# A change to a kernel

A Trainium2 kernel in raw Bass. Each change is traced through the code before it is run; then its result is given, and at the end why.

## The inputs

The reference program's inputs, by name, type and shape:

~~~text
x: float32 [6250, 128]
src: int32 [106250]
dst: int32 [106250]
edge_weight: float32 [106250]
L0_gnn_W1: float32 [257, 128]
L0_gnn_b1: float32 [128]
L0_gnn_W2: float32 [128, 128]
L0_gnn_b2: float32 [128]
L0_gnn_U1: float32 [256, 128]
L0_gnn_c1: float32 [128]
L0_gnn_U2: float32 [128, 128]
L0_gnn_c2: float32 [128]
L1_gnn_factors: float32 [6250, 128]
L1_gnn_Wm: float32 [256, 128]
L1_gnn_bm: float32 [128]
L1_gnn_Wc: float32 [256, 128]
L1_gnn_bc: float32 [128]
L2_gnn_W: float32 [4, 128, 32]
L2_gnn_a_l: float32 [4, 32]
L2_gnn_a_r: float32 [4, 32]
L3_gnn_W_in: float32 [2, 128, 128]
L3_gnn_W_out: float32 [2, 128, 128]
~~~

## The kernel

This version passes the check below. Parts that the changes do not touch are left out, as marked.

~~~python
from contextlib import ExitStack
import concourse.bass as bass
from concourse import mybir
P = 128
E = 106250
N = 6250
F = 128
HEADS = 4
HID = F // HEADS
EB = 512
CT = EB // P
NB = -(-E // EB)
NB += -NB % CT
EP = NB * EB
T = EP // P
TC = -(-T // P)
TL = T - (TC - 1) * P
TQ = 8
PP = T // TQ
EVEN = PP // 16 * 16
assert T % TQ == 0 and 96 == EVEN < PP <= P
NG = -(-N // EB)
NT = NG * CT
NP = NT * P
NR = -(-N // P)
CLEARED = (0, 16, 32)
GROUP_TILES = [min(CT, NR - g * CT) for g in range(NG)]
SLOTS = 4
RING = 8
STRETCH = 8
START_TURN = 6
DEEP = 4
assert NB % (2 * STRETCH) == 0 and STRETCH * CT * 4 == P
BIG = 3.0e38
LN_EPS = 1e-5
ALU = mybir.AluOpType
ACT = mybir.ActivationFunctionType
# ... lines 38 to 64 left out
def gnn_program(nc, a, out):
    ctx = ExitStack()
    def sb(name, shape, dt=F32):
        return ctx.enter_context(nc.sbuf_tensor(name, shape, dt))
    def ps(name):
        return ctx.enter_context(nc.psum_tensor(name, [P, EB], F32))
    def sem(name):
        return ctx.enter_context(nc.semaphore(name))
    def dram(name, shape, dt=F32):
        return nc.dram_tensor(name, shape, dt, kind="Internal").ap()
    with ctx:
# ... lines 76 to 123 left out
        RT = STRETCH * CT
        NS = NB // STRETCH
# ... lines 126 to 142 left out
        ones_row = sb("ones_row", [1, P], BF16)
        bank = [ps(f"bank{k}") for k in range(8)]
        agg, aggT, y_nm, prod = recv[0:2], scan, recv[2:4], [sb(f"prod{s}", [P, EB]) for s in range(2)]
        xT_new, recv_o = den, same
        firsts = x_new
        v_done = sem("v_done")
        a_done = sem("a_done")
        node_got = [sem(f"node_got{g}") for g in range(NG)]
        scattered = [sem(f"scattered{s}") for s in range(2)]
        firsts_got = sem("firsts_got")
        n_gath_free = sem("n_gath_free"); e_kept = sem("e_kept"); n_rows_kept = sem("n_rows_kept")
        n_agg = sem("n_agg")
        n_agg_free = sem("n_agg_free")
        n_agg_turned = sem("n_agg_turned")
        n_aggT = sem("n_aggT")
        n_hid_ps = sem("n_hid_ps")
        n_hid = sem("n_hid")
        n_rows_ps = sem("n_rows_ps")
        n_rows_free = sem("n_rows_free")
        n_var = sem("n_var")
        n_std = sem("n_std")
        n_scale = sem("n_scale"); n_y_free = sem("n_y_free")
        n_x = sem("n_x")
        n_x_turned_a = sem("n_x_turned_a")
        n_x_turned_v = sem("n_x_turned_v")
        n_x_bank_free = sem("n_x_bank_free")
        n_xT_new = sem("n_xT_new")
        n_tab_ps = sem("n_tab_ps")
        n_recv_ps = sem("n_recv_ps")
        n_bank_free = {b: sem(f"n_bank{b}_free") for b in (3, 5, 7)}
        n_heads = sem("n_heads")
        n_tab = sem("n_tab")
        n_recv = sem("n_recv")
        n_recv_sc = sem("n_recv_sc"); n_recv_all = sem("n_recv_all")
        n_stored = [sem(f"n_stored{s}") for s in range(2)]
        n_recv_stored = [sem(f"n_recv_stored{s}") for s in range(2)]
        n_scat_all = sem("n_scat_all")
        n_first_out = sem("n_first_out")
        n_load = sem("n_load"); n_load_ready = sem("n_load_ready")
        out_done = sem("out_done"); cleared = sem("cleared")
        gathered = [sem(f"gathered{s}") for s in range(RING)]
        e_gath_free = sem("e_gath_free")
        factor_out = [sem(f"factor_out{s}") for s in range(RING)]
        recv_in = [sem(f"recv_in{s}") for s in range(SLOTS)]
        meta_in = [sem(f"meta_in{s}") for s in range(SLOTS)]
        e_recv_free = sem("e_recv_free")
        e_meta_free = sem("e_meta_free")
        e_same = sem("e_same"); e_same_free = sem("e_same_free")
        e_pre = sem("e_pre"); e_pre_free = sem("e_pre_free")
        e_hid = sem("e_hid"); e_hid_free = sem("e_hid_free")
        e_msg = sem("e_msg"); e_msg_free = sem("e_msg_free")
        e_scan = sem("e_scan"); e_scan_free = sem("e_scan_free")
        e_back = sem("e_back"); e_back_free = sem("e_back_free")
        e_rows = sem("e_rows")
        stored = [sem(f"stored{s}") for s in range(SLOTS)]
        t_cb_free = sem("t_cb_free"); t_gath_free = sem("t_gath_free")
        e_go = sem("e_go"); e_go_free = sem("e_go_free")
        over_cleared = sem("over_cleared"); over_made = sem("over_made")
        def part(q, s, unroll, n):
            lo = q * (unroll * n) + s * n
            return slice(lo, lo + n) if isinstance(q, int) else bass.ds(lo, n)
        with ExitStack() as pctx:
            def psb(name, shape, dt=F32):
                return pctx.enter_context(nc.sbuf_tensor(name, shape, dt))
            used = {"gath": 0, "x": 0}
            def carve(where, shape, dt=F32):
                n = shape[0] * (shape[1] if len(shape) > 1 else 1)
                words = n // {BF16: 2, U8: 4}.get(dt, 1)
                flat = gath_all[:, :, :, :].rearrange("p s c f -> p (s c f)") if where == "gath" else x_nm[:, :, :].rearrange("p t f -> p (t f)")
                t = flat[:, used[where]:used[where] + words]
                used[where] += words
                t = t if dt == F32 else t.bitcast(dt)
                return t.rearrange("p (a b) -> p a b", b=shape[1]) if len(shape) > 1 else t
# ... lines 216 to 246 left out
            def psem(name):
                return pctx.enter_context(nc.semaphore(name))
# ... lines 249 to 260 left out
            fac_stored = [psem(f"fac_stored{s}") for s in range(SLOTS)]
            run = TQ * P
            left = E - (PP - 1) * run
            def flat(t):
                return t.rearrange("p c k -> p (c k)")
            with nc.Block() as block:
                @block.sync
                def _(sp):
                    sp.wait_ge(filled, 3)
                    sp.sem_inc(filled, -3)
                    for lo, hi in ((0, EVEN), (EVEN, PP - 1)):
                        sp.dma_start(flat(dst_r)[lo:hi, :], a["dst"][lo * run:hi * run].rearrange("(p k) -> p k", k=run)).then_inc(loaded, 16)
                    sp.dma_start(flat(dst_r)[PP - 1:PP, 0:left], a["dst"][E - left:E].rearrange("(p k) -> p k", p=1)).then_inc(loaded, 16)
                    with nc.allow_non_contiguous_dma("one word of each tile"):
                        for lo, hi in ((0, EVEN), (EVEN, PP - 1)):
                            sp.dma_start(prev_r[lo + 1:hi + 1, :], a["dst"][lo * run:hi * run].rearrange("(p k) -> p k", k=run)[:, run - 1:run]).then_inc(loaded, 16)
                    for lo, hi in ((0, EVEN), (EVEN, PP - 1)):
                        sp.dma_start(flat(src_r)[lo:hi, :], a["src"][lo * run:hi * run].rearrange("(p k) -> p k", k=run)).then_inc(loaded, 16)
                    sp.dma_start(flat(src_r)[PP - 1:PP, 0:left], a["src"][E - left:E].rearrange("(p k) -> p k", p=1)).then_inc(loaded, 16)
                    with nc.allow_non_contiguous_dma("one word of each tile"):
# ... lines 281 to 314 left out
                    for lo, hi in ((0, EVEN), (EVEN, PP)):
                        for m, r in enumerate((goes, bar, first_b)):
                            sp.dma_start(meta_d[m, :].rearrange("(p k) -> p k", k=run)[lo:hi, :], flat(r)[lo:hi, :]).then_inc(written, 16)
                        sp.dma_start(last_first_d[0, :].rearrange("(p c) -> p c", c=TQ)[lo:hi, :], lasts_b[lo:hi, :]).then_inc(written, 16)
                    sp.dma_start(weight_d[0:1, E:EP], zeros[0:1, 0:EP - E]).then_inc(written, 16)
# ... lines 320 to 326 left out
                    for lo, hi in ((0, EVEN), (EVEN, N - whole * P)):
                        sp.dma_start(x_nm[lo:hi, whole, :], a["x"][whole * P + lo:whole * P + hi, :]).then_inc(n_load, 16)
                    for free, n in ((n_agg_free, 2), (n_rows_free, 2), (n_x_bank_free, 1), (n_bank_free[7], 1), (n_bank_free[5], 1), (n_bank_free[3], 1),
                                    (e_gath_free, RING), (e_recv_free, SLOTS), (e_meta_free, SLOTS), (e_same_free, 2), (e_go_free, 2),
                                    (e_pre_free, 2), (e_hid_free, 2), (e_msg_free, 2), (e_scan_free, 2), (e_back_free, 2),
# ... lines 332 to 396 left out
                def _(pool):
                    pool.memset(flat(dst_r)[96:P, :], N).then_inc(filled, 1)
                    pool.wait_ge(filled, 1)
                    pool.memset(flat(src_r)[96:P, :], 0).then_inc(filled, 1)
                    pool.wait_ge(filled, 2)
                    pool.memset(first_dst[:, :], N).then_inc(p_done, 1)
                    pool.memset(last_dst[:, :], N).then_inc(p_done, 1)
                    pool.memset(prev_r[:, :], -1).then_inc(p_done, 1)
                    pool.memset(ident[:, :], 0.0).then_inc(p_done, 1)
                    pool.memset(eps[:, :], LN_EPS).then_inc(p_done, 1)
                    pool.memset(over_head[:, :], 0.0).then_inc(p_done, 1)
                    pool.memset(tail[:, :], float(EP)).then_inc(p_done, 1)
                    pool.iota(node_i[:, :], pattern=[[P, NT]], base=0, channel_multiplier=1).then_inc(p_done, 1)
                    pool.iota(count_i[:, :], pattern=[[1, P]], base=0, channel_multiplier=0).then_inc(p_done, 1)
                    pool.iota(ahead_i[:, :], pattern=[[-1, P]], base=0, channel_multiplier=1).then_inc(p_done, 1)
                    pool.memset(below_all[:, :], 1.0).then_inc(p_done, 1)
                    pool.wait_ge(p_done, 11)
                    pool.sem_inc(p_done, -11)
                    pool.sem_inc(counted, 1)
                    pool.sem_inc(filled, 1)
                    pool.affine_select(out=ident[:, :], in_=ident[:, :], compare_op=ALU.not_equal, fill=1.0, base=0,
                                       pattern=[[-1, P]], channel_multiplier=1).then_inc(ident_done, 1)
                    pool.affine_select(out=over_head[:, :], in_=over_head[:, :], compare_op=ALU.not_equal, fill=1.0, base=0,
                                       pattern=[[-1, RT * HEADS], [0, HID]], channel_multiplier=1).then_inc(ident_done, 1)
                    pool.affine_select(out=below_all[:, :], in_=below_all[:, :], compare_op=ALU.is_gt, fill=0.0, base=0,
                                       pattern=[[1, NT]], channel_multiplier=-1).then_inc(ident_done, 1)
                    pool.wait_ge(dst_written, 32)
                    pool.sem_inc(dst_written, -32)
                    pool.wait_ge(tiles_ready, 1)
                    pool.sem_inc(tiles_ready, -1)
                    for g in range(4):
                        for t in range(quarter[g], quarter[g + 1]):
                            pool.indirect_dma_start(out=found[:, t, :], out_offset=None, in_=dst_d[:, :],
                                                    in_offset=bass.IndirectOffsetOnAxis(ap=tiles_i[:, t:t + 1], axis=0)).then_inc(found_in[g], 16)
                @block.vector
                def _(v):
# ... lines 433 to 486 left out
                    v.sem_inc(tiles_ready, 1)
                    v.tensor_tensor(flat(goes)[0:PP, 1:run], flat(dst_f)[0:PP, 1:run], flat(dst_f)[0:PP, 0:run - 1], ALU.is_equal).then_inc(v_done, 1)
                    v.tensor_tensor(flat(goes)[0:PP, 0:1], flat(dst_f)[0:PP, 0:1], prev_f[0:PP, :], ALU.is_equal).then_inc(v_done, 1)
                    v.wait_ge(v_done, 2)
# ... lines 491 to 494 left out
                    chain(v.tensor_tensor_scan(flat(span_f)[0:PP, :], flat(begins)[0:PP, :], flat(begins)[0:PP, :], 0.0, ALU.mult, ALU.add))
                    chain(v.tensor_scalar(flat(ends)[0:PP, 0:run - 1], flat(begins)[0:PP, 1:run], -1.0, 1.0, ALU.mult, ALU.add))
                    chain(v.memset(ends[0:PP, :, P - 1:P], 1.0))
                    chain(v.tensor_tensor(begins[0:PP, :, :], span_f[0:PP, :, :], count_k[0:PP, :].unsqueeze(1).to_broadcast([PP, TQ, P]), ALU.is_equal))
# ... lines 499 to 657 left out
        def node_phase(k):
# ... lines 659 to 685 left out
            def nodes(q, s):
                return slice(tiles(q, s).start * P, tiles(q, s).stop * P)
            def gpsimd(pool):
                def gather(q, s):
                    g = 2 * q + s
                    if g == 0 or g - 1 in checked:
                        upto = min([c for c in checked if c >= g], default=NG - 1)
                        pool.wait_ge(e_kept, pool.value_load(need[0:1, upto:upto + 1], min_val=1, max_val=NB) if upto < NG - 1 else NB)
                        pool.sem_inc(n_rows_kept, 1)
                    if k == 3:
                        pool.wait_ge(t_gath_free, 1)
                        pool.sem_inc(t_gath_free, -1)
                    elif g >= len(ring):
                        pool.wait_ge(n_gath_free, 1)
                        pool.sem_inc(n_gath_free, -1)
                    for c in range(GROUP_TILES[g]):
                        t = g * CT + c
                        pool.indirect_dma_start(out=ring[g % len(ring)][:, c, 0:width], out_offset=None, in_=from_d[:, :],
                                                in_offset=bass.IndirectOffsetOnAxis(ap=end_i[:, t:t + 1], axis=0)).then_inc(node_got[g], 16)
                def scatter(q, s):
                    pool.wait_ge(n_recv_sc, 1)
                    pool.sem_inc(n_recv_sc, -1)
                    for c in range(GROUP_TILES[2 * q + s]):
                        t = (2 * q + s) * CT + c
                        pool.indirect_dma_start(out=(first_score_d if k == 2 else first_d)[:, :],
                                                out_offset=bass.IndirectOffsetOnAxis(ap=(start_i if k == 2 else close_i)[:, t:t + 1], axis=0),
                                                in_=(score_o if k == 2 else recv_o)[s][:, c, :], in_offset=None).then_inc(scattered[s], 16)
                work = [(0, gather)] * gathers + [({1: 8, 2: NG - 1}.get(k, 0), scatter)] * makes_recv
                if work:
                    straight(NG, 2, *work)
                if k == 1:
                    for s in range(RING):
                        pool.wait_ge(factor_out[s], 16)
                        pool.sem_inc(factor_out[s], -16)
                if makes_recv:
                    pool.wait_ge(n_recv_all, 1)
                    pool.sem_inc(n_recv_all, -1)
                    for c in range(TC):
                        pool.indirect_dma_start(out=first_scores[:, c, :] if k == 2 else firsts[c // CT][:, c % CT, :], out_offset=None, in_=(score_d if k == 2 else recv_d)[:, :],
                                                in_offset=bass.IndirectOffsetOnAxis(ap=(first_dst if k == 2 else last_dst)[:, c:c + 1], axis=0)).then_inc(firsts_got, 16)
                if gathers:
                    pool.sem_inc(e_kept, -NB)
                    pool.sem_inc(n_rows_kept, -1 - len(checked))
# ... lines 729 to 773 left out
            def vector(v):
# ... lines 775 to 778 left out
                def tiled(t, w):
                    return t[:, 0:w * F].rearrange("p (t f) -> p t f", f=F)
# ... lines 781 to 861 left out
                    x = x_nm[:, tiles(q, s), :]
                    v.wait_ge(n_x_turned_v, 1)
                    v.sem_inc(n_x_turned_v, -1)
                    chain(v.tensor_tensor(x, x, c2[:, :].unsqueeze(1).to_broadcast([P, GROUP_TILES[2 * q + s], F]), ALU.add))
                def receivers(q, s):
                    w = GROUP_TILES[2 * q + s]
                    if q > 0:
                        v.wait_ge(n_recv_stored[s], 16)
                        v.sem_inc(n_recv_stored[s], -16)
                        v.wait_ge(scattered[s], q * (16 * CT) + 16 * tiles_of[s] * scattered_before)
                    if k != 2:
                        v.wait_ge(n_recv_ps, 1)
                        v.sem_inc(n_recv_ps, -1)
                        chain(v.tensor_copy(recv_o[s][:, 0:w, :], tiled(bank[recv_bank], w)))
                        v.sem_inc(n_bank_free[recv_bank], 1)
                    else:
                        v.wait_ge(n_heads, 1)
                        v.sem_inc(n_heads, -1)
                        v.wait_ge(n_recv_ps, 1)
                        v.sem_inc(n_recv_ps, -1)
                        e = bank[recv_bank][:, 0:2 * w * HEADS].rearrange("p (t m h) -> p m t h", t=w, m=2)
                        v.tensor_copy(rows[s][:, 0:w, F:F + HEADS], e[:, 0, :, :]).then_inc(v_done, 1)
                        v.tensor_copy(score_o[s][:, 0:w, :], e[:, 1, :, :]).then_inc(v_done, 1)
                        v.wait_ge(v_done, 2)
                        v.sem_inc(v_done, -2)
                        v.sem_inc(n_bank_free[recv_bank], 1)
                        v.sem_inc(n_tab, 1)
                    v.sem_inc(n_recv, 1)
                    v.sem_inc(n_recv_sc, 1)
                work = [(new + 3, receivers)] * makes_recv + [(new + 3, add_c2)] * (k == 0) + [(late + 1, normalize)] * norm + [(late, update), (0, aggregate)] * gathers
                straight(NG, 2, *work)
                if k in (3, 4):
                    for s in range(2):
                        left = (NG + 1 - s) // 2 if k == 3 else 1
                        v.wait_ge(n_stored[s], 16 * left)
                        v.sem_inc(n_stored[s], -16 * left)
                if makes_recv:
                    for s in range(2):
                        v.wait_ge(n_recv_stored[s], 16)
                        v.sem_inc(n_recv_stored[s], -16)
                    v.sem_inc(n_recv_all, 1)
            def scalar(act):
                def chain(ins):
                    ins.then_inc(a_done, 1)
                    act.wait_ge(a_done, 1)
                    act.sem_inc(a_done, -1)
                def keep_aggT(q, s):
                    n = GROUP_TILES[2 * q + s] * P
                    act.wait_ge(n_agg_turned, 1)
                    act.sem_inc(n_agg_turned, -1)
                    act.sem_inc(n_agg_free, 1)
                    act.activation(aggT[s][:, 0:n], agg_ps[s][:, 0:n], ACT.Copy).then_inc(n_aggT, 1)
                def hidden(q, s):
                    n = GROUP_TILES[2 * q + s] * P
                    act.wait_ge(n_hid_ps, 1)
                    act.sem_inc(n_hid_ps, -1)
                    if k == 5:
                        chain(act.activation(hid[s][:, 0:n], hid_ps[:, 0:n], ACT.Copy))
                    elif k == 4:
                        chain(act.activation(hid[s][:, 0:n], hid_ps[:, 0:n], ACT.Relu))
                        chain(act.activation(xT[:, nodes(q, s)], hid_ps[:, 0:n], ACT.Relu))
                    else:
                        chain(act.activation(hid[s][:, 0:n], hid_ps[:, 0:n], ACT.Relu, bias=(c1 if k == 1 else bc)[:, 0:1]))
                    act.sem_inc(n_hid, 1)
                def deviation(q, s):
                    w = GROUP_TILES[2 * q + s]
                    act.wait_ge(n_var, w)
                    act.sem_inc(n_var, -w)
                    act.activation(std[s][:, 0:w], mv[s][:, 0:w, 1], ACT.Sqrt, bias=eps[:, 0:1]).then_inc(n_std, 1)
                def scaled_rows(q, s):
                    w = GROUP_TILES[2 * q + s]
                    x, y = x_nm[:, tiles(q, s), :], y_nm[s][:, 0:w, :]
                    act.wait_ge(n_scale, 1)
                    act.sem_inc(n_scale, -1)
                    for c in range(w):
                        act.activation(x[:, c, :], y[:, c, :], ACT.Identity, bias=shift[s][:, c:c + 1], scale=scale[s][:, c:c + 1]).then_inc(a_done, 1)
                    act.wait_ge(a_done, w)
                    act.sem_inc(a_done, -w)
                    act.sem_inc(n_x, 1)
                    act.sem_inc(n_tab, 1)
                    if 2 * q + s + 2 < NG:
                        act.sem_inc(n_y_free, 1)
                def turned_x(q, s):
                    n = GROUP_TILES[2 * q + s] * P
                    act.wait_ge(n_x_turned_a, 1)
                    act.sem_inc(n_x_turned_a, -1)
                    chain(act.activation(xT[:, nodes(q, s)], x_ps[:, 0:n], ACT.Copy))
                    act.sem_inc(n_x_bank_free, 1)
                    if k == 0:
                        act.sem_inc(n_x_turned_v, 1)
                    if by_matmul:
                        act.sem_inc(n_xT_new, 1)
                def table(q, s):
                    w = GROUP_TILES[2 * q + s]
                    if q > 0:
                        act.wait_ge(n_stored[s], 16)
                        act.sem_inc(n_stored[s], -16)
                    act.wait_ge(n_tab_ps, 1)
                    act.sem_inc(n_tab_ps, -1)
                    chain(act.activation(rows[s][:, 0:w, 0:F], tab_ps[:, 0:w * F].rearrange("p (t f) -> p t f", f=F), ACT.Copy))
                    act.sem_inc(n_bank_free[7], 1)
                    act.sem_inc(n_heads if k == 2 else n_tab, 1)
                work = ([(new + 2, table)] * (w_tab is not None) + [(new + 1, turned_x)] * turn + [(late + 1, scaled_rows)] * (k == 3) + [(late, deviation)] * norm
                        + [(1, hidden), (0, keep_aggT)] * dense)
                straight(NG, 2, *work)
                if w_tab is not None:
                    for s in range(2):
                        act.wait_ge(n_stored[s], 16)
                        act.sem_inc(n_stored[s], -16)
            def tensor(pe):
                def turn_agg(q, s):
                    pe.wait_ge(n_agg, 1)
                    pe.sem_inc(n_agg, -1)
                    for c in range(GROUP_TILES[2 * q + s]):
                        ins = pe.transpose(agg_ps[s][:, c * P:(c + 1) * P], agg[s][:, c, :], ident[:, :])
                    ins.then_inc(n_agg_turned, 1)
                def product(q, s):
                    n = GROUP_TILES[2 * q + s] * P
                    pe.wait_ge(n_aggT, 1)
                    pe.sem_inc(n_aggT, -1)
                    pe.matmul(hid_ps[:, 0:n], wa, aggT[s][:, 0:n], start=True, stop=False)
                    pe.matmul(hid_ps[:, 0:n], wx, xT[:, nodes(q, s)], start=False, stop=True).then_inc(n_hid_ps, 1)
                def product_rows(q, s):
                    pe.wait_ge(n_hid, 1)
                    pe.sem_inc(n_hid, -1)
                    pe.wait_ge(n_rows_free, 1)
                    pe.sem_inc(n_rows_free, -1)
                    for c in range(GROUP_TILES[2 * q + s]):
                        ins = pe.matmul(rows_ps[s][:, c * P:(c + 1) * P], hid[s][:, c * P:(c + 1) * P], back[:, :], start=True, stop=True)
                    ins.then_inc(n_rows_ps, 1)
                def turn_x(q, s):
                    if norm:
                        pe.wait_ge(n_x, 1)
                        pe.sem_inc(n_x, -1)
                    pe.wait_ge(n_x_bank_free, 1)
                    pe.sem_inc(n_x_bank_free, -1)
                    for c in range(GROUP_TILES[2 * q + s]):
                        ins = pe.transpose(x_ps[:, c * P:(c + 1) * P], x_nm[:, (2 * q + s) * CT + c, :], ident[:, :])
                    ins.then_inc(n_x_turned_a, 1)
                def tables(q, s):
                    pe.wait_ge(n_xT_new, 1)
                    pe.sem_inc(n_xT_new, -1)
                    for w, b, ready in ((w_tab, 7, n_tab_ps), (w_recv, recv_bank, n_recv_ps)):
                        if w is None:
                            continue
                        pe.wait_ge(n_bank_free[b], 1)
                        pe.sem_inc(n_bank_free[b], -1)
                        n = 2 * HEADS if b == 3 else F
                        for c in range(GROUP_TILES[2 * q + s]):
                            ins = pe.matmul(bank[b][:, c * n:(c + 1) * n], xT[:, nodes(q, s).start + c * P:nodes(q, s).start + (c + 1) * P], w, start=True, stop=True)
                        ins.then_inc(ready, 1)
                work = ([(new + 2, tables)] * by_matmul + [(new + 1, turn_x)] * turn
                        + [(2, product_rows), (1, product), (0, turn_agg)] * dense)
                straight(NG, 2, *work)
            if gathers:
                started["node"] += 1
            if makes_recv:
                started["scatter"] += 1
            return gpsimd, sync, tensor, scalar, vector
        def edge_phase(k):
            expands = k == 1
            table, width = (joint_d[0:NR * P, :], 2 * F) if k == 1 else (send_d, F)
            landed = joint if k == 1 else gath
            pre_ps, msg_ps, back_ps = bank[0:2], bank[2:4], bank[4:6]
            before = started["edge"]
            firsts_before, scatters = started["firsts"], started["scatter"]
            rounds = NB // RING
            def gpsimd(pool):
                def gather(q, s):
                    pool.wait_ge(e_gath_free, 1)
                    pool.sem_inc(e_gath_free, -1)
                    if k == 1 and q > 0:
                        pool.wait_ge(factor_out[s], 16)
                        pool.sem_inc(factor_out[s], -16)
                    for c in range(CT):
                        t = (q * RING + s) * CT + c
                        pool.indirect_dma_start(out=landed[s][:, c, 0:width], out_offset=None, in_=table[:, :],
                                                in_offset=bass.IndirectOffsetOnAxis(ap=src_cols[:, t:t + 1], axis=0)).then_inc(gathered[s], 16)
                straight(NB, RING, (0, gather))
            def sync(sp):
                if expands:
                    sp.wait_ge(n_scat_all, 1)
                    sp.sem_inc(n_scat_all, -1)
                    sp.wait_ge(firsts_got, 16 * (firsts_before + TC))
                    by_tile = first_d[0:EP, :].rearrange("(b p c) f -> b p c f", p=P, c=CT)
                    for c in range(TC):
                        n = P if c < TC - 1 else TL
                        sp.dma_start(by_tile[c * P // CT:(c * P + n) // CT, P - 1, :, :], firsts[c // CT][0:n, c % CT, :]).then_inc(n_first_out, 16)
                    sp.wait_ge(n_first_out, 16 * TC)
                    sp.sem_inc(n_first_out, -16 * TC)
                def load(q, s):
                    sp.wait_ge(e_meta_free, 1)
                    sp.sem_inc(e_meta_free, -1)
                    sp.dma_start(meta[s][:, :], meta_d[1, part(q, s, SLOTS, EB)].partition_broadcast(P)).then_inc(meta_in[s], 16)
                    sp.wait_ge(e_recv_free, 1)
                    sp.sem_inc(e_recv_free, -1)
                    sp.dma_start(recv[s][:, :, :], first_d[part(q, s, SLOTS, EB), :].rearrange("(p c) f -> p c f", c=CT)).then_inc(recv_in[s], 16)
                    sp.dma_start(wrow[s][:, :], weight_d[:, part(q, s, SLOTS, EB)]).then_inc(recv_in[s], 16)
                if expands:
                    steps(sp, NB, SLOTS, (0, load))
            def tensor(pe):
                def senders(q, s):
                    r = s % SLOTS
                    if expands:
                        pe.wait_ge(recv_in[r], 32)
                        pe.sem_inc(recv_in[r], -32)
                        pe.wait_ge(e_same, 1)
                        pe.sem_inc(e_same, -1)
                    pe.wait_ge(e_pre_free, 1)
                    pe.sem_inc(e_pre_free, -1)
                    pe.wait_ge(gathered[s], (q + 1) * (16 * CT) + 16 * CT * rounds * before)
                    b, g = pre_ps[s % 2], landed[s]
                    if not expands:
                        for c in range(CT):
                            ins = pe.transpose(b[:, c * P:(c + 1) * P], g[:, c, 0:F], ident[:, :])
                        ins.then_inc(e_pre, 1)
                        return
                    for c in range(CT):
                        pe.matmul(b[:, c * P:(c + 1) * P], g[:, c, 0:F], ident[:, :], start=c == 0, stop=False, is_transpose=True)
                    pe.matmul(b[:, :], w1w[:, :], wrow[r][:, :], start=False, stop=False)
                    for c in range(CT):
                        ins = pe.matmul(b[:, c * P:(c + 1) * P], recv[r][:, c, :], same[s % 2][:, c, :], start=False, stop=c == CT - 1)
                    ins.then_inc(e_pre, 1)
                def message(q, s):
                    pe.wait_ge(e_hid, 1)
                    pe.sem_inc(e_hid, -1)
                    pe.wait_ge(e_msg_free, 1)
                    pe.sem_inc(e_msg_free, -1)
                    pe.matmul(msg_ps[s % 2][:, :], w2[:, :], hid[s % 2][:, :], start=True, stop=True).then_inc(e_msg, 1)
                def turn_back(q, s):
                    pe.wait_ge(e_scan, 1)
                    pe.sem_inc(e_scan, -1)
                    pe.wait_ge(e_back_free, 1)
                    pe.sem_inc(e_back_free, -1)
                    for c in range(CT):
                        ins = pe.transpose(back_ps[s % 2][:, c * P:(c + 1) * P], scan[s % 2][:, c * P:(c + 1) * P], ident[:, :])
                    ins.then_inc(e_back, 1)
                steps(pe, NB, RING, (0, senders), *[(1, message)] * expands, (3 if expands else 2, turn_back))
# ... lines 1100 to 1139 left out
            def vector(v):
                if expands:
                    for s in range(2):
                        v.wait_ge(scattered[s], 16 * scatters * sum(GROUP_TILES[s::2]))
                    v.sem_inc(n_scat_all, 1)
                def chain(ins):
                    ins.then_inc(v_done, 1)
                    v.wait_ge(v_done, 1)
                    v.sem_inc(v_done, -1)
                def same_receiver(q, s):
                    v.wait_ge(e_same_free, 1)
                    v.sem_inc(e_same_free, -1)
                    for c in range(CT):
                        ins = v.tensor_scalar(same[s % 2][:, c, :], ahead[:, :], span_cols[:, part(q, s * CT + c, SLOTS * CT, 1)], None, ALU.is_le)
                    ins.then_inc(e_same, 1)
                def reduce(q, s):
                    v.wait_ge(meta_in[s], 16)
                    v.sem_inc(meta_in[s], -16)
                    v.wait_ge(e_msg if expands else e_pre, 1)
                    v.sem_inc(e_msg if expands else e_pre, -1)
                    v.sem_inc(e_hid_free if expands else e_gath_free, 1)
                    v.wait_ge(e_scan_free, 1)
                    v.sem_inc(e_scan_free, -1)
                    src = (msg_ps if expands else pre_ps)[s % 2][:, :]
                    go_on = meta[s][:, :]
                    chain(v.tensor_tensor_scan(scan[s % 2][:, :], go_on, src, scan[1 - s % 2][:, EB - 1:EB],
                                               ALU.add if expands else ALU.mult, ALU.max if expands else ALU.add))
                    v.sem_inc(e_msg_free if expands else e_pre_free, 1)
                    v.sem_inc(e_meta_free, 1)
                    v.sem_inc(e_scan, 1)
                if expands:
                    steps(v, NB, SLOTS, (0, same_receiver), (2, reduce))
                else:
                    steps(v, NB, SLOTS, (0, reduce))
            started["edge"] += 1
            return gpsimd, sync, tensor, scalar, vector
        def mean_phase(k):
            table, pre_ps, back_ps, sums = send_d, bank[0:4], bank[4:8], scan + den
            before, rounds = started["edge"], NB // RING
            base, loads = NB * started["mean"], NB // RING
            base_stored, base_marks = 16 * (NB // SLOTS) * started["mean"], 16 * (loads // 2) * started["mean"]
            def gpsimd(pool):
                for i in range(NB):
                    s = i % RING
                    if i >= RING:
                        pool.wait_ge(e_pre, base + i - RING + 1)
                    for c in range(CT):
                        t = i * CT + c
                        pool.indirect_dma_start(out=gath[s][:, c, 0:F], out_offset=None, in_=table[:, :],
                                                in_offset=bass.IndirectOffsetOnAxis(ap=src_cols[:, t:t + 1], axis=0)).then_inc(gathered[s], 16)
            def sync(sp):
                def load_marks(j):
                    if j >= 2:
                        sp.wait_ge(e_scan, base + (j - 1) * RING)
                    sp.dma_start(marks[j % 2], meta_d[0, j * RING * EB:(j + 1) * RING * EB].partition_broadcast(P)).then_inc(meta_in[j % 2], 16)
                def store(i):
                    sp.wait_ge(e_rows, base + i + 1)
                    sp.dma_start(scan_d[i * EB:(i + 1) * EB, :].rearrange("(p c) f -> p c f", c=CT), rows_flat[i % SLOTS][:, :, :]).then_inc(stored[i % SLOTS], 16)
                def kept(i):
                    sp.wait_ge(stored[i % SLOTS], base_stored + 16 * (i // SLOTS + 1))
                    sp.sem_inc(e_kept, 1)
                load_marks(0)
                load_marks(1)
                for i in range(NB):
                    store(i)
                    if i >= 2:
                        kept(i - 2)
                    if i % RING == RING - 1 and i // RING + 2 < loads:
                        load_marks(i // RING + 2)
                kept(NB - 2)
                kept(NB - 1)
            def tensor(pe):
                def senders(i):
                    s, b = i % RING, pre_ps[i % DEEP]
                    pe.wait_ge(gathered[s], (i // RING + 1) * (16 * CT) + 16 * CT * rounds * before)
                    if i >= DEEP:
                        pe.wait_ge(e_scan, base + i - DEEP + 1)
                    for c in range(CT):
                        ins = pe.transpose(b[:, c * P:(c + 1) * P], gath[s][:, c, 0:F], ident[:, :])
                    ins.then_inc(e_pre, 1)
                def turn_back(i):
                    pe.wait_ge(e_scan, base + i + 1)
                    if i >= DEEP:
                        pe.wait_ge(e_rows, base + i - DEEP + 1)
                    for c in range(CT):
                        ins = pe.transpose(back_ps[i % DEEP][:, c * P:(c + 1) * P], sums[i % DEEP][:, c * P:(c + 1) * P], ident[:, :])
                    ins.then_inc(e_back, 1)
                for i in range(NB):
                    senders(i)
                    if i >= DEEP - 1:
                        turn_back(i - DEEP + 1)
                for i in range(NB - DEEP + 1, NB):
                    turn_back(i)
            def scalar(act):
                for i in range(NB):
                    if i >= SLOTS:
                        act.wait_ge(e_kept, i - SLOTS + 1)
                    act.wait_ge(e_back, base + i + 1)
                    act.activation(rows_flat[i % SLOTS][:, :, :], back_ps[i % DEEP][:, :].rearrange("p (c f) -> p c f", f=F), ACT.Copy).then_inc(e_rows, 1)
            def vector(v):
                for i in range(NB):
                    j = i // RING
                    if i % RING == 0:
                        v.wait_ge(meta_in[j % 2], base_marks + 16 * (j // 2 + 1))
                    if i >= DEEP:
                        v.wait_ge(e_back, base + i - DEEP + 1)
                    if i > 0:
                        v.wait_ge(e_scan, base + i)
                    v.wait_ge(e_pre, base + i + 1)
                    go_on = marks[j % 2][:, (i % RING) * EB:(i % RING + 1) * EB]
                    v.tensor_tensor_scan(sums[i % DEEP][:, :], go_on, pre_ps[i % DEEP][:, :], sums[(i - 1) % DEEP][:, EB - 1:EB], ALU.mult, ALU.add).then_inc(e_scan, 1)
            started["edge"] += 1
            started["mean"] += 1
            return gpsimd, sync, tensor, scalar, vector
        def relation_phase():
            same_ring = [same[0], same[1]] + [d[:, :].rearrange("p (c e) -> p c e", e=P) for d in den]
            pre_ps, back_ps, go_ps = bank[0:2], bank[4:6], bank[6:8]
            firsts_before, scatters = started["firsts"], started["scatter"]
            def gpsimd(pool):
                pool.memset(over_head[:, :], 0.0).then_inc(over_cleared, 1)
                pool.wait_ge(over_cleared, 1)
                pool.sem_inc(over_cleared, -1)
                pool.affine_select(out=over_head[:, :], in_=over_head[:, :], compare_op=ALU.not_equal, fill=1.0, base=0,
                                   pattern=[[-1, RT * HEADS], [0, HID]], channel_multiplier=1).then_inc(over_made, 1)
            def sync(sp):
                sp.wait_ge(n_scat_all, 1)
                sp.sem_inc(n_scat_all, -1)
                sp.wait_ge(firsts_got, 16 * (firsts_before + TC))
                by_tile = first_d[0:EP, :].rearrange("(b p c) f -> b p c f", p=P, c=CT)
# ... lines 1269 to 1284 left out
            def tensor(pe):
                def senders(q, s):
                    pe.wait_ge(e_same, 1)
                    pe.sem_inc(e_same, -1)
                    pe.wait_ge(e_pre_free, 1)
                    pe.sem_inc(e_pre_free, -1)
                    b = pre_ps[s % 2]
                    for c in range(CT):
                        o = b[:, c * P:(c + 1) * P]
                        pe.matmul(o, factor[s][:, c, :], ident[:, :], start=True, stop=False, is_transpose=True)
                        ins = pe.matmul(o, recv[s][:, c, :], same_ring[s][:, c, :], start=False, stop=True)
                    ins.then_inc(e_pre, 1)
                def go_row(q, s):
                    pe.wait_ge(recv_in[s], 48)
                    pe.sem_inc(recv_in[s], -48)
                    pe.wait_ge(e_go_free, 1)
                    pe.sem_inc(e_go_free, -1)
                    pe.matmul(go_ps[s % 2][:, :], ones_row[:, :], meta[s][0:1, :], start=True, stop=True).then_inc(e_go, 1)
                def turn_back(q, s):
                    pe.wait_ge(e_scan, 1)
                    pe.sem_inc(e_scan, -1)
                    pe.wait_ge(e_back_free, 1)
                    pe.sem_inc(e_back_free, -1)
                    for c in range(CT):
                        ins = pe.transpose(back_ps[s % 2][:, c * P:(c + 1) * P], scan[s % 2][:, c * P:(c + 1) * P], ident[:, :])
                    ins.then_inc(e_back, 1)
                steps(pe, NB, SLOTS, (0, go_row), (0, senders), (2, turn_back))
# ... lines 1312 to 1341 left out
                    act.sem_inc(e_kept, 1)
            def vector(v):
                for s in range(2):
                    v.wait_ge(scattered[s], 16 * scatters * sum(GROUP_TILES[s::2]))
                v.sem_inc(n_scat_all, 1)
                v.sem_inc(e_same_free, 2)
                def chain(ins):
                    ins.then_inc(v_done, 1)
                    v.wait_ge(v_done, 1)
                    v.sem_inc(v_done, -1)
                def same_receiver(q, s):
                    v.wait_ge(e_same_free, 1)
                    v.sem_inc(e_same_free, -1)
                    v.tensor_tensor(same_ring[s][:, :, :], ahead[:, :].unsqueeze(1).to_broadcast([P, CT, P]),
                                    span_cols[:, part(q, s, SLOTS, CT)].unsqueeze(2).to_broadcast([P, CT, P]), ALU.is_le).then_inc(e_same, 1)
                def reduce(q, s):
                    v.wait_ge(e_go, 1)
                    v.sem_inc(e_go, -1)
                    v.wait_ge(e_hid, 1)
                    v.sem_inc(e_hid, -1)
                    v.wait_ge(e_scan_free, 1)
                    v.sem_inc(e_scan_free, -1)
                    chain(v.tensor_tensor_scan(scan[s % 2][:, :], go_ps[s % 2][:, :], hid[s % 2][:, :], scan[1 - s % 2][:, EB - 1:EB], ALU.mult, ALU.add))
                    v.sem_inc(e_hid_free, 1)
                    v.sem_inc(e_go_free, 1)
                    v.sem_inc(e_scan, 1)
                steps(v, NB, SLOTS, (0, same_receiver), (2, reduce))
                v.wait_ge(e_same_free, 4)
                v.sem_inc(e_same_free, -2)
            return gpsimd, sync, tensor, scalar, vector
        def attention_phase():
            U, SB = 2 * STRETCH, STRETCH
            fac_ps, wv_ps, back_ps, hold_ps, cb = bank[0:2], bank[2:4], bank[4:6], bank[6], bank[7]
            R = SB * CT
            firsts_before, scatters = started["firsts"], started["scatter"]
            def gpsimd(pool):
                def gather(q, s):
                    pool.wait_ge(t_gath_free, 1)
                    pool.sem_inc(t_gath_free, -1)
                    for c in range(CT):
                        t = (q * U + s) * CT + c
                        pool.indirect_dma_start(out=gath[s][:, c, :], out_offset=None, in_=att_d[:, :],
                                                in_offset=bass.IndirectOffsetOnAxis(ap=src_cols[:, t:t + 1], axis=0)).then_inc(t_gathered[s], 16)
                straight(NB, U, (0, gather))
            def sync(sp):
                sp.wait_ge(n_scat_all, 1)
                sp.sem_inc(n_scat_all, -1)
                sp.wait_ge(firsts_got, 16 * (firsts_before + TC))
                by_tile = first_score_d[0:EP, :].rearrange("(b p c) f -> b p c f", p=P, c=CT)
                for c in range(TC):
                    n = P if c < TC - 1 else TL
                    sp.dma_start(by_tile[c * P // CT:(c * P + n) // CT, 0, :, :], first_scores[0:n, c, :]).then_inc(n_first_out, 16)
                sp.wait_ge(n_first_out, 16 * TC)
                sp.sem_inc(n_first_out, -16 * TC)
                def load(q, b):
                    if not (isinstance(q, int) and q == 0):
                        sp.wait_ge(t_hold_free, 1)
                        sp.sem_inc(t_hold_free, -1)
                    sp.dma_start(score_in[b][:, :, :], first_score_d[part(q, b, 2, SB * EB), :].rearrange("(b p c) f -> p b (c f)", p=P, c=CT)).then_inc(t_score_in[b], 16)
                steps(sp, NS, 2, (0, load))
            def tensor(pe):
                pe.wait_ge(over_made, 1)
                pe.sem_inc(over_made, -1)
                def turn_receivers(q, s):
                    if s % SB != 2:
                        return
                    b = s // SB
                    pe.wait_ge(t_score_in[b], 16)
                    pe.sem_inc(t_score_in[b], -16)
                    pe.transpose(hold_ps[:, 0:P], score_in[b][:, :, :].rearrange("p b f -> p (b f)"), ident[:, :]).then_inc(t_er, 1)
                def stretch(q, s):
                    if s % SB != SB - 1:
                        return
                    b = s // SB
                    pe.wait_ge(t_em, 1)
                    pe.sem_inc(t_em, -1)
                    pe.wait_ge(t_cb_free, 1)
                    pe.sem_inc(t_cb_free, -1)
                    pe.transpose(cb[:, 0:P], send_c[:, :], ident[:, :]).then_inc(t_scoreT, 1)
                    pe.wait_ge(t_last, 1)
                    pe.sem_inc(t_last, -1)
                    pe.matmul(cb[0:HEADS, P:P + R], head_of[:, :], spread[:, 0:R], start=True, stop=True).then_inc(t_lastT, 1)
                    pe.wait_ge(t_carry, 1)
                    pe.sem_inc(t_carry, -1)
                    pe.matmul(cb[:, 160:160 + R], head_ofT[:, :], max_carry[:, 0:R], start=True, stop=True).then_inc(t_carryT, 1)
                    pe.wait_ge(t_exp_p, 1)
                    pe.sem_inc(t_exp_p, -1)
                    pe.transpose(cb[:, 192:192 + P], weight_c[:, :], ident[:, :])
                    pe.wait_ge(t_dlast, 1)
                    pe.sem_inc(t_dlast, -1)
                    pe.matmul(cb[0:HEADS, 320:320 + 2 * R], head_of[:, :], spread[:, 0:2 * R], start=True, stop=True).then_inc(t_dlastT, 1)
                    pe.wait_ge(t_dcarry, 1)
                    pe.sem_inc(t_dcarry, -1)
                    pe.matmul(cb[:, 384:384 + R], head_ofT[:, :], sum_carry[:, 0:R], start=True, stop=True).then_inc(t_dcarryT, 1)
                    pe.wait_ge(t_sum, 1)
                    pe.sem_inc(t_sum, -1)
                    pe.transpose(cb[:, 0:P], sum_c[:, :], ident[:, :]).then_inc(t_sumT, 1)
                def turn_weighted(q, s):
                    pe.wait_ge(t_weighted, 1)
                    pe.sem_inc(t_weighted, -1)
                    for c in range(CT):
                        ins = pe.transpose(wv_ps[s % 2][:, c * P:(c + 1) * P], gath[s][:, c, 0:F], ident[:, :])
                    ins.then_inc(e_msg, 1)
                    for c in range(CT):
                        t = (s % SB) * CT + c
                        ins = pe.matmul(fac_ps[s % 2][:, c * P:(c + 1) * P], over_head[:, t * P:(t + 1) * P], factor_c[s // SB][:, :], start=True, stop=True)
                    ins.then_inc(e_pre, 1)
                def turn_back(q, s):
                    pe.wait_ge(e_scan, 1)
                    pe.sem_inc(e_scan, -1)
                    for c in range(CT):
                        ins = pe.transpose(back_ps[s % 2][:, c * P:(c + 1) * P], scan[s % 2][:, c * P:(c + 1) * P], ident[:, :])
                    ins.then_inc(e_back, 1)
                steps(pe, NB, U, (11, turn_back), (9, turn_weighted), (0, turn_receivers), (1, stretch), phase=SB // 2)
# ... lines 1456 to 1508 left out
            def vector(v):
                for s in range(2):
                    v.wait_ge(scattered[s], 16 * scatters * sum(GROUP_TILES[s::2]))
                v.sem_inc(n_scat_all, 1)
                def chain(ins):
                    ins.then_inc(v_done, 1)
# ... lines 1515 to 1586 left out
                    lo = (s % SB) * CT * HEADS
                    w = weight_em[s // SB][:, lo:lo + CT * HEADS].rearrange("p (c h) -> p c h", h=HEADS).unsqueeze(3).to_broadcast([P, CT, HEADS, HID])
                    wh_rows = gath[s][:, :, 0:F].rearrange("p c (h d) -> p c h d", h=HEADS)
                    v.tensor_tensor(wh_rows, wh_rows, w, ALU.mult).then_inc(t_weighted, 1)
                def add_up(q, s):
                    v.wait_ge(e_pre, 1)
                    v.sem_inc(e_pre, -1)
                    v.wait_ge(e_hid, 1)
                    v.sem_inc(e_hid, -1)
                    chain(v.tensor_tensor_scan(scan[s % 2][:, :], fac_ps[s % 2][:, :], hid[s % 2][:, :], scan[1 - s % 2][:, EB - 1:EB], ALU.mult, ALU.add))
                    v.sem_inc(e_scan, 1)
                steps(v, NB, U, (9, weigh), (10, add_up), (0, hold), (1, stretch), phase=SB // 2)
                v.sem_inc(t_hold_free, -2)
            return gpsimd, sync, tensor, scalar, vector
        def run(*programs):
            with nc.Block() as block:
                @block.gpsimd
                def _(pool):
                    for gpsimd, sync, tensor, scalar, vector in programs:
                        gpsimd(pool)
                @block.sync
                def _(sp):
                    for gpsimd, sync, tensor, scalar, vector in programs:
                        sync(sp)
                @block.tensor
                def _(pe):
                    for gpsimd, sync, tensor, scalar, vector in programs:
                        tensor(pe)
                @block.scalar
                def _(act):
                    for gpsimd, sync, tensor, scalar, vector in programs:
                        scalar(act)
                @block.vector
                def _(v):
                    for gpsimd, sync, tensor, scalar, vector in programs:
                        vector(v)
        run(node_phase(0))
        for k in range(1, 6):
            if k == 2:
                sweep = relation_phase()
            elif k == 3:
                sweep = attention_phase()
            elif k >= 4:
                sweep = mean_phase(k)
            else:
                sweep = edge_phase(k)
            if k <= 3:
                started["firsts"] += TC
            run(sweep, node_phase(k))
_INS = ['x', 'src', 'dst', 'edge_weight', 'L0_gnn_W1', 'L0_gnn_b1', 'L0_gnn_W2', 'L0_gnn_b2', 'L0_gnn_U1', 'L0_gnn_c1',
        'L0_gnn_U2', 'L0_gnn_c2', 'L1_gnn_factors', 'L1_gnn_Wm', 'L1_gnn_bm', 'L1_gnn_Wc', 'L1_gnn_bc', 'L2_gnn_W',
        'L2_gnn_a_l', 'L2_gnn_a_r', 'L3_gnn_W_in', 'L3_gnn_W_out']
def kernel(**inputs):
    import numpy as _np
    import concourse.bacc as _bacc
    from concourse import mybir as _mybir
    from concourse.bass_utils import run_bass_kernel_spmd as _run
    nc = _bacc.Bacc("TRN2", target_bir_lowering=False, num_devices=1)
    arrays, args = {}, {}
    for name in _INS:
        array = _np.ascontiguousarray(inputs[name])
        arrays[f"in_{name}_dram"] = array
        args[name] = nc.dram_tensor(f"in_{name}_dram", array.shape, _mybir.dt.from_np(array.dtype), kind="ExternalInput").ap()
    out = nc.dram_tensor("out_0_dram", (N, F), F32, kind="ExternalOutput").ap()
    gnn_program(nc, args, out)
    r = _run(nc, [arrays], core_ids=[0])
    return r.results[0]["out_0_dram"]
~~~

## The check

Each version is built for the chip and then run in the instruction-level simulator with its race detector on. The run must end, and the outputs must be finite and agree with the reference within bounds. A version can fail by a data race, a semaphore race, a deadlock, NaN or inf, wrong values, a read of memory that it has not written, or a refusal by the build. The simulator fills memory that was never written with NaN and refuses most reads of bytes that still belong to an earlier tile.

## Change 1, to the kernel above

~~~diff
--- before.py
+++ after.py
@@ -176,7 +176,7 @@
         n_recv_sc = sem("n_recv_sc"); n_recv_all = sem("n_recv_all")
         n_stored = [sem(f"n_stored{s}") for s in range(2)]
         n_recv_stored = [sem(f"n_recv_stored{s}") for s in range(2)]
-        n_scat_all = sem("n_scat_all")
+        n_scat_all = sem("n_scat_all"); n_tab_all = sem("n_tab_all")
         n_first_out = sem("n_first_out")
         n_load = sem("n_load"); n_load_ready = sem("n_load_ready")
         out_done = sem("out_done"); cleared = sem("cleared")
@@ -895,6 +895,7 @@
                         left = (NG + 1 - s) // 2 if k == 3 else 1
                         v.wait_ge(n_stored[s], 16 * left)
                         v.sem_inc(n_stored[s], -16 * left)
+                    v.sem_inc(n_tab_all, 1)
                 if makes_recv:
                     for s in range(2):
                         v.wait_ge(n_recv_stored[s], 16)
@@ -968,6 +969,7 @@
                     for s in range(2):
                         act.wait_ge(n_stored[s], 16)
                         act.sem_inc(n_stored[s], -16)
+                    act.sem_inc(n_tab_all, 1)
             def tensor(pe):
                 def turn_agg(q, s):
                     pe.wait_ge(n_agg, 1)
@@ -1027,6 +1029,8 @@
             firsts_before, scatters = started["firsts"], started["scatter"]
             rounds = NB // RING
             def gpsimd(pool):
+                pool.wait_ge(n_tab_all, 1)
+                pool.sem_inc(n_tab_all, -1)
                 def gather(q, s):
                     pool.wait_ge(e_gath_free, 1)
                     pool.sem_inc(e_gath_free, -1)
@@ -1179,6 +1183,8 @@
             base, loads = NB * started["mean"], NB // RING
             base_stored, base_marks = 16 * (NB // SLOTS) * started["mean"], 16 * (loads // 2) * started["mean"]
             def gpsimd(pool):
+                pool.wait_ge(n_tab_all, 1)
+                pool.sem_inc(n_tab_all, -1)
                 for i in range(NB):
                     s = i % RING
                     if i >= RING:
@@ -1224,6 +1230,7 @@
                     for c in range(CT):
                         ins = pe.transpose(back_ps[i % DEEP][:, c * P:(c + 1) * P], sums[i % DEEP][:, c * P:(c + 1) * P], ident[:, :])
                     ins.then_inc(e_back, 1)
+                pe.wait_ge(n_x_bank_free, 1)
                 for i in range(NB):
                     senders(i)
                     if i >= DEEP - 1:
@@ -1375,6 +1382,8 @@
             R = SB * CT
             firsts_before, scatters = started["firsts"], started["scatter"]
             def gpsimd(pool):
+                pool.wait_ge(n_tab_all, 1)
+                pool.sem_inc(n_tab_all, -1)
                 def gather(q, s):
                     pool.wait_ge(t_gath_free, 1)
                     pool.sem_inc(t_gath_free, -1)
@@ -1620,7 +1629,7 @@
                 def _(v):
                     for gpsimd, sync, tensor, scalar, vector in programs:
                         vector(v)
-        run(node_phase(0))
+        programs = [node_phase(0)]
         for k in range(1, 6):
             if k == 2:
                 sweep = relation_phase()
@@ -1632,7 +1641,8 @@
                 sweep = edge_phase(k)
             if k <= 3:
                 started["firsts"] += TC
-            run(sweep, node_phase(k))
+            programs += [sweep, node_phase(k)]
+        run(*programs)
 _INS = ['x', 'src', 'dst', 'edge_weight', 'L0_gnn_W1', 'L0_gnn_b1', 'L0_gnn_W2', 'L0_gnn_b2', 'L0_gnn_U1', 'L0_gnn_c1',
         'L0_gnn_U2', 'L0_gnn_c2', 'L1_gnn_factors', 'L1_gnn_Wm', 'L1_gnn_bm', 'L1_gnn_Wc', 'L1_gnn_bc', 'L2_gnn_W',
         'L2_gnn_a_l', 'L2_gnn_a_r', 'L3_gnn_W_in', 'L3_gnn_W_out']
~~~

### Trace

1. The diff in order.
   - Hunk 1 adds semaphore `n_tab_all`.
   - Hunk 2: in the node phases k=3 and 4, the vector queue increments it after its `n_stored` waits.
   - Hunk 3: where `w_tab is not None`, the scalar queue increments it after its `n_stored` waits.
   - Hunks 4, 5 and 7: the gpsimd programs of `edge_phase`, `mean_phase` and `attention_phase` wait for 1 and subtract 1 at their start.
   - Hunk 6: the tensor program of `mean_phase` gets `pe.wait_ge(n_x_bank_free, 1)`, which subtracts nothing.
   - Hunks 8 and 9: six `run` calls, each its own `nc.Block()`, become one `run(*programs)` over 11 programs. The five boundaries node(k-1) to sweep(k) vanish.

2. Sizes. E=106250 gives NB=208, T=832, TC=7, TL=64. N=6250 gives NG=13 and NR=49; groups 0 to 11 have 4 tiles and group 12 has 1. `rounds` = `loads` = 26.

3. Do the `n_tab_all` counts balance? Waits come at sweeps 1, 3, 4 and 5. Vector gives one at node 3 and one at node 4. Scalar gives one at each node phase with a `w_tab`. Node 0 must feed `joint_d`, and node 2 has `n_heads` in `table`, so both run `table`. The definition of `w_tab` is left out. Relation gathers no table, which fits none at k=1. Four increments then meet four waits: 0 to 1 to 0 each time. Each increment depends on sweep work behind the previous wait, so two cannot pile up.

4. Do programs built early capture stale or late counters? All phases are now built before any runs. The printed closures use locals: `before`, `firsts_before`, `scatters`, `base`, `base_stored`, `base_marks`, `scattered_before`. The `started` updates happen in the same order as before. No printed closure reads `started` while being traced.

5. Node 0 to edge 1. Pool's last act in node 0 is `wait_ge(n_recv_all, 1)`, given by vector after all its groups and the `n_recv_stored` waits; next comes `n_tab_all` from act. The first gather therefore follows the work of both. Vector writes `same`, which is `recv_o`: it had waited for the stores, and edge's vector begins with `wait_ge(scattered[s], ...)`, so the scatters have read it. SP's loads into `recv` follow `n_scat_all` from vector. PE writes bank 0 only after `gathered[0]` reaches its count, hence after act evacuated `tab_ps` and `x_ps` and vector evacuated its bank. This boundary is ordered.

6. Node 1 to relation 2 has no `n_tab_all`. Pool's `memset(over_head)` follows `n_recv_all` in its own queue, so vector, and with it the producers it consumed, are finished. Vector writes `same_ring`, that is `same` and `den`, after the `scattered` waits. `den` is `xT_new`; the printed `tables` reads `xT`, and its last product was consumed by vector through `n_recv_ps`. SP waits for `n_scat_all` and `firsts_got`, 16*(before+7), before touching `firsts`. Relation's lines 1269 to 1284 are left out and not judged. PE's `go_row` needs `recv_in` of 48, from loads which that SP program issues. The new rows in `scan_d` follow scans on vector, which come after node 1's aggregation on the same queue. No unordered pair appears in the printed lines.

7. Could `e_same_free` confuse phases? Edge 1 leaves 2 once its consumers finish, relation adds 2, and its end waits for 4 and subtracts 2. The same queue subtracts, and the last wait demands all returns.

8. Node 2 to attention 3. PE's first write is bank 6 after `over_made` and `t_score_in[0]`; SP issues that load after `n_scat_all`. Bank 7, `cb`, waits for `t_em`. Node 2's `tab_ps` in bank 7 was read by act before `n_heads`, which vector awaited before every `n_recv`. Pool reads `att_d` only after act has drained `n_stored` for both slots, 16 each, so all rows have landed; the Trainium skill's DMA page says the full 16 of a dedicated count is what means landed. Earlier stores in a slot were drained one by one by `table` at q>0, so no in-flight pair shares the count.

9. Node 3 to mean 4: is the x bank free? The last `n_tab` leaves `scaled_rows` before `turned_x` for that group, so vector may publish `n_tab_all` while act still reads `x_ps`. PE's queue has `turn_x(12)` before the mean program; it takes `n_x_bank_free` from 1 to 0, and act returns 1 only after `chain(act.activation(xT...))`. The new wait therefore holds PE until that read has completed. The PSUM page says two engines on one bank and quadrant raise an error, so this line is essential.

10. Other node banks: where the phase is `dense`, as node 4 is, `rows_ps` groups 11 and 12 are read by vector's update before `n_tab_all`, and PE's first transpose awaits `gathered[0]`, which comes after it. There `hid_ps` was read before `n_hid`, which PE consumed. These close.

11. Is `xT` in node 4's `product` ordered after node 3's `turned_x`? PE passed the step 9 wait, and that increment follows the completed write of `xT`. Yes.

12. Node 4 to mean 5: whether node 4 turns x is left out. If not, `n_x_bank_free` stays 1 and the unconsuming wait passes; if so, it acts as in step 9. Act's extra `xT` write is chained before `n_hid`. `rows_ps` closes as in step 10. The wait cannot hang either way.

13. SP's `load_marks(0)` and `load_marks(1)` have no gate at j<2. For mean 5, mean 4's SP waited for `e_rows` of all 208 blocks, so old marks are read. For node buffers that `marks` might share, SP's node stores follow `n_tab`, hence the late vector and act work. Where `marks` lies, and node `sync`, are left out.

14. `e_kept` in mean 5: act first waits for it at i=4, after `e_back` of blocks 0 to 3, which needs pool past node 4's `sem_inc(e_kept, -208)`. SP's `kept(0)` likewise depends on new rows. No old 208 can satisfy a wait.

15. `scan_d` rewritten in mean 5: node 4's gathers were consumed by vector's aggregation before `n_tab_all`. `rows_flat` writes follow `e_back`, hence the same chain, after vector's `n_stored` waits. For `sums[0]`, PE's old reads of `aggT` precede the transposes behind `e_pre`.

16. Weighing: the riskiest new access is mean 4's transpose into banks 0 to 3 against act's last `x_ps` read, closed by `pe.wait_ge(n_x_bank_free, 1)`. The remaining risk is aliasing in left-out lines, chiefly `marks`, where a data race would come first. The forecast is a pass.

Verdict before the run: it passes the check (chance of passing: 75 in 100).

### Result

The version passed the check. It also gave the right result on a Trainium2 chip.

## Why change 1 passed

A near version failed with a data race:

~~~text
PsumBankConflict: PSUM bank conflict (core 0): PE WRITE(bank6) and the earlier Activation READ(bank6) both use PSUM bank 6, partitions 0-31, and nothing orders them: the earlier instruction is Activation instruction #2481 and engine PE is only synchronized with Activation instructions through #2480.
Prior Instruction I-29338 : ACT Activation out=[dt.float32@xT_set+6144:[[6656, 128], [1, 128]]] in=[dt.float32@bank6_set:[[512, 128], [1, 128]], 0, 1, 0] func=ActivationFunctionType.Copy  update:S[a_done]++1
[cut]
~~~

From that version to this one:

~~~diff
--- before.py
+++ after.py
@@ -1231,4 +1231,5 @@
                         ins = pe.transpose(back_ps[i % DEEP][:, c * P:(c + 1) * P], sums[i % DEEP][:, c * P:(c + 1) * P], ident[:, :])
                     ins.then_inc(e_back, 1)
+                pe.wait_ge(n_x_bank_free, 1)
                 for i in range(NB):
                     senders(i)
~~~

The place that could most easily have broken is the join of node phase 3 and mean phase 4, where one `nc.Block()` now holds both. In `scaled_rows`, `act.sem_inc(n_tab, 1)` comes before `turned_x` reads `x_ps`. At k=3 `turned_x` posts nothing to vector, because `n_x_turned_v` is only for k=0. So `n_tab_all`, posted by vector, does not cover that last read.

The near version lacks only `pe.wait_ge(n_x_bank_free, 1)`. Its message shows the pair: an Activation Copy from bank6 into `xT_set+6144` (12*512, so group 12), and a PE write to bank6. PE was synchronized through #2480, the read being #2481. In `mean_phase`, bank 6 is `back_ps[2]`, so the write is likely `turn_back(2)`. That this is mean phase 4 is likely; the message names no phase.

With the line, PE, having taken the count from 1 to 0 in its last `turn_x`, waits until `act.sem_inc(n_x_bank_free, 1)`, which follows `chain(act.activation(xT...))`, hence the completed read. The wait subtracts nothing, so the count remains 1. The rule comes from the message, and the Trainium skill's PSUM page says the same: two engines on one bank and quadrant at once are an error.

The trace in hindsight. The forecast was right. Step 9 decided it: it found that `n_tab` precedes `turned_x` and that the new wait closes the gap. Step 16 is false in "mean 4's transpose into banks 0 to 3 against act's last `x_ps` read": the message puts that read in bank6, and in `mean_phase` bank 6 belongs to `back_ps`, `bank[4:8]`, at index 2, so the writer at risk is `turn_back`, not `senders`. Step 5 is false in "Pool's last act in node 0 is `wait_ge(n_recv_all, 1)`": that is its last wait, and after it the same branch issues `TC`, that is seven, `indirect_dma_start` calls counted by `firsts_got`; the order which the step draws from it still holds, because `n_tab_all` is awaited after them in the same queue. The other printed numbers recount correctly: 208 blocks, 832 tiles, 13 groups, 26 rounds, 11 programs, five boundaries.

Steps 3, 6, 10, 12 and 13 rested partly on left-out lines. The pass settles for the check the doubts on the `n_tab_all` count and on where `marks` lies; the chip run gave the right result.

To carry over. When separate blocks are merged into one, check for each PSUM bank that the next phase's first writer is ordered after the previous phase's last reader on every engine, since a "rows stored" signal may be posted before another read of the same group.
